# A change to a kernel

A Trainium2 kernel in Tile. Each change is traced through the code before it is run; then its result is given, and at the end why.

## The inputs

From the reference program:

~~~python
kernel_name = 'mk_conv_preact_d4_conv_nchw64_d0df46'
~~~

The reference program's inputs, by name, type and shape:

~~~text
x: float32 [4, 64, 256, 256]
L0_conv_w_in: float32 [384, 64]
L0_conv_w_dw: float32 [384, 1, 3, 3]
L0_conv_fft_filter: float32 [384, 1, 1, 8, 5]
L0_conv_w_out: float32 [64, 192]
L1_conv_kernel: float32 [64, 64, 3, 3]
L2_conv_core: float32 [64, 64, 1, 1]
L2_conv_periphery: float32 [8]
L2_conv_threshold: float32 [1]
L2_conv_scale: float32 [1]
L3_conv_weights1: float32 [64, 64, 16, 16, 2]
L3_conv_weights2: float32 [64, 64, 16, 16, 2]
~~~

## The kernel

This version passes the check below. Parts that the changes do not touch are left out, as marked.

~~~python
from contextlib import ExitStack
from itertools import count
import numpy as np
import concourse.bass as bass
import concourse.tile as tile
from concourse import mybir
from concourse._compat import with_exitstack
F32 = mybir.dt.float32
U32 = mybir.dt.uint32
AF = mybir.ActivationFunctionType
ALU = mybir.AluOpType
PSUM = bass.MemoryType.PSUM
DRAM = bass.MemoryType.DRAM
C = 64
HID = 192
PATCH = 8
# ... lines 17 to 41 left out
def _fno_dft(H, W):
    m = MODES
    kh = np.concatenate([np.arange(m), np.arange(-m, 0)])
    kw = np.arange(m)
    ah = 2 * np.pi * np.outer(np.arange(H), kh) / H
    eh = np.stack([np.cos(ah), -np.sin(ah)], -1).reshape(128, H // 128, 4 * m)
    aw = 2 * np.pi * np.outer(np.arange(W), kw) / W
    cw, sw = np.cos(aw), np.sin(aw)
    ew = np.stack([np.concatenate([cw, -sw], 1), np.concatenate([sw, cw], 1)], 1)
    ew = ew.reshape(W // 128, 128, 2, 2 * m)
    ei = np.stack([np.cos(ah), -np.sin(ah)], 0).transpose(2, 0, 1)
    ei = ei.reshape(2, m, 2, H).transpose(2, 1, 0, 3).reshape(2 * m, 2, H)
    ck = np.where(kw == 0, 1.0, 2.0)[:, None] / (H * W)
    iw = np.concatenate([ck * cw.T, -ck * sw.T], 0)
    return eh, ew, ei, np.concatenate([iw] * 4, 0)
def _constants(H, W):
    eh, ew, ei, iw = _fno_dft(H, W)
# ... lines 59 to 63 left out
    half = np.arange(128) // C
    ones = half[:, None] == half[None, :]
    g32 = (np.arange(128) % 32) // (C // GROUPS)
    avg32 = (g32[:, None] == g32[None, :]) / np.sum(g32 == 0)
    chan = np.arange(128) % C
    sel32 = np.stack([np.arange(128)[:, None] + 32 * k == chan[None, :] for k in range(2)], 1)
    sel32[32:] = False
    out = {
        "c_ident": np.eye(128), "c_avg32": avg32, "c_sel32": sel32, "c_kext": _patch_kernel(), "c_avg": avg, "c_avgp": avgp, "c_avgx": avgx,
        "c_ones": ones, "c_eh": eh, "c_ew": ew, "c_ei": ei, "c_iw": iw,
    }
    return {k: np.ascontiguousarray(v, dtype=np.float32) for k, v in out.items()}
def _layouts(i):
# ... lines 77 to 83 stand in the diff
        "x": a["x"],
        "w_in": a["L0_conv_w_in"][by_block].T,
        "w_dw": a["L0_conv_w_dw"].reshape(2 * HID, 9)[order].reshape(3, 128, 9).transpose(1, 0, 2),
        "filt": a["L0_conv_fft_filter"].reshape(2 * HID, 40)[order].T,
        "w_out": a["L0_conv_w_out"].T[by_class],
        "k3": a["L1_conv_kernel"].transpose(1, 2, 3, 0),
        "core": a["L2_conv_core"].reshape(C, C).T,
        "peri": np.broadcast_to(a["L2_conv_periphery"], (128, 8)),
# ... lines 92 to 98 left out
class _Net:
    def __init__(self, ctx, tc, a):
        self.tc, self.nc, self.a = tc, tc.nc, a
        self.B, _, self.H, self.W = a["x"].shape
        nc = self.nc
        cp = self.cp = ctx.enter_context(tc.tile_pool(name="const", bufs=1))
        self.sp = ctx.enter_context(tc.tile_pool(name="stat", bufs=2))
        dp = ctx.enter_context(tc.tile_pool(name="scratch", bufs=1, space=DRAM))
        self.xs = [
# ... lines 108 to 116 stand in the diff
        self.r = [cp.tile([128, self.B], F32, name=f"r{n}") for n in range(4)]
        self.nb = [cp.tile([128, self.B], F32, name=f"nb{n}") for n in range(4)]
    def load(self, name, pool=None):
        src = self.a[name]
        t = (pool or self.cp).tile(list(src.shape), F32, name=f"sb_{name}")
        self.nc.sync.dma_start(t, src)
        return t
    def after(self, dma, ins):
        why = mybir.DependencyInfo(mybir.DependencyClass.Sync, mybir.DependencyReason.DATA)
        self.tc.add_manual_dep(dma.ins, ins.ins.name, why, reason="pace")
    def slot(self, k, name):
        return self.slots.tile([128, 11, self.W + 2], F32, tag=f"y{k}", name=name)
    def next_norms(self):
        for parts in list(self.norms):
# ... lines 131 to 137 stand in the diff
    def sums_parts(self, n, b, acc, c, size):
        nc, sp = self.nc, self.sp
        def aggregate(mv):
            t = sp.tile([128, 2], F32, tag="sums", name=f"sums{n}_{b}")
            nc.vector.tensor_reduce(t, acc.rearrange("p k s -> p s k"), mybir.AxisListType.X, ALU.add)
            nc.vector.tensor_scalar(t, t, 1.0 / size, None, ALU.mult)
            nc.vector.tensor_copy(mv[:, 0:1], t[:, 0:1])
            d = sp.tile([128, 1], F32, tag="sumd", name=f"sumd{n}_{b}")
# ... lines 146 to 149 left out
    def group_norm_parts(self, n, b, bst, avg=None):
        same, moved = avg or (self.avg, self.avg)
        nc, sp = self.nc, self.sp
        mv = sp.tile([128, 2], F32, tag="mv", name=f"mv{n}_{b}")
        if callable(bst):
            bst(mv)
        else:
            nc.vector.bn_aggr(mv, bst.rearrange("p n s -> p (n s)"))
        yield
        ps = self.small(f"gn{n}_{b}")
        nc.tensor.matmul(ps[:, 0:1], same, mv[:, 0:1], start=True, stop=True)
        if moved is not same:
            nc.tensor.matmul(ps[:, 1:2], moved, mv[:, 0:1], start=True, stop=True)
        gm = sp.tile([128, 1], F32, tag="gm", name=f"gm{n}_{b}")
        nc.vector.tensor_copy(gm, ps[:, 0:1])
        d = sp.tile([128, 1], F32, tag="gd", name=f"gd{n}_{b}")
        nc.vector.tensor_sub(d, mv[:, 0:1], gm)
        q = sp.tile([128, 1], F32, tag="gq", name=f"gq{n}_{b}")
        nc.vector.scalar_tensor_tensor(q, d, d, mv[:, 1:2], ALU.mult, ALU.add)
        if moved is not same:
# ... lines 170 to 173 left out
        v = sp.tile([128, 1], F32, tag="gv", name=f"gvs{n}_{b}")
# ... lines 175 to 178 left out
    def group_norm32_parts(self, n, b, bst):
        nc, sp, avg, sel = self.nc, self.sp, self.avg32, self.sel32
        mv = sp.tile([128, 2, 2], F32, tag="mv2", name=f"mv{n}_{b}")
        for k in range(2):
            nc.vector.bn_aggr(mv[:, k, :], bst[:, k].rearrange("p n s -> p (n s)"))
        yield
        ps = self.small(f"gn{n}_{b}")
        nc.tensor.matmul(ps[:, 0:2], avg, mv[:, :, 0], start=True, stop=True)
        rn = sp.tile([128, 2, 2], F32, tag="rn2", name=f"rn{n}_{b}")
        gm = sp.tile([128, 2], F32, tag="gm2", name=f"gm{n}_{b}")
        nc.vector.tensor_copy(gm, ps[:, 0:2])
        d = sp.tile([128, 2], F32, tag="gd2", name=f"gd{n}_{b}")
# ... lines 191 to 196 left out
        v = sp.tile([128, 2], F32, tag="gv2", name=f"gvs{n}_{b}")
# ... lines 198 to 207 left out
    def normalize(self, dst, src, n, b, p0=0, p1=128):
# ... lines 209 to 211 left out
    def layer0(self, dst):
        with ExitStack() as ctx:
            self._layer0(ctx, dst)
    def _layer0(self, ctx, dst):
        tc, nc, a, B, H, W = self.tc, self.nc, self.a, self.B, self.H, self.W
        pool = lambda name, bufs, **k: ctx.enter_context(tc.tile_pool(name=name, bufs=bufs, **k))
        pp = pool("l0p", 1, space=PSUM)
        turn = count()
        def quad(name):
            return pp.tile([128, 4, 512], F32, tag=f"p{next(turn) % 2}", name=name)
        self.small = lambda name: quad(name)[:, 0, :]
        P = PATCH
        HW2 = W // 2
        NP = H // P
        HC = W // P // 2 + 1
        CW = 2 * HC
        NJ = H // 8
        Q = 32
        NC = 112
        PB = HID // 4
        NR = 11
        L = CW * NR
        NG = PB // 4
        halves = [slice(0, C), slice(C, 128)]
        quarters = [slice(k * Q, (k + 1) * Q) for k in range(4)]
        blocks = [(b, i0) for b in range(B) for i0 in range(-1, NP, NR)]
# ... lines 238 to 244 stand in the diff
        src_t = a["x"].rearrange("b c (j s r) w -> b c j s r w", r=4, s=2)
        def input_stats(t, k, bst):
            tf = t.rearrange("p r w -> p (r w)")
            n = 4 * W // 512
            for i in range(n):
                nc.vector.bn_stats(bst[:, k * n + i, :], tf[:, i * 512 : (i + 1) * 512])
        new_bst0 = lambda b: self.sp.tile([128, NJ * 4 * W // 512, 6], F32, tag="bst0", name=f"bst0_{b}")
        ctx_a = ExitStack()
        p_a = ctx_a.enter_context(tc.tile_pool(name="l0a", bufs=1))
        p_s = ctx_a.enter_context(tc.tile_pool(name="l0as", bufs=7))
        filt, kext = self.load("filt", p_a), self.load("c_kext", p_a)
        wdw = self.load("w_dw", p_a)
        tab = p_a.tile([128, 6, 5, 225], F32, name="tab")
        kx = p_a.tile([128, 17, 17], F32, name="kx")
        def tables(t):
# ... lines 260 to 262 left out
            at = lambda y, x: kx[:, y : y + 15, x : x + 15]
            for y in range(3):
                w = lambda x: wdw[:, t, 3 * y + x : 3 * y + x + 1]
                o = lambda c: tab[:, y, c].rearrange("p (u v) -> p u v", v=15)
                nc.vector.tensor_scalar(o(0), at(y, 0), w(0), None, ALU.mult)
                nc.vector.tensor_scalar(o(1), at(y, 2), w(2), None, ALU.mult)
                nc.vector.scalar_tensor_tensor(o(2), at(y, 1), w(1), o(0), ALU.mult, ALU.add)
                nc.vector.scalar_tensor_tensor(o(3), at(y, 1), w(1), o(1), ALU.mult, ALU.add)
                nc.vector.scalar_tensor_tensor(o(4), at(y, 2), w(2), o(2), ALU.mult, ALU.add)
# ... lines 272 to 275 left out
        ROWS = {"own": {6: 3, 7: 0}, "next": {6: 2, 7: 4}}
        COLS = {"own": {6: 2, 7: 0}, "next": {6: 1, 7: 3}}
        def pieces():
# ... lines 279 to 281 left out
            for base, rk, ck in ((32, "own", "own"), (96, "own", "next"), (112, "next", "own"), (140, "next", "next")):
# ... lines 283 to 293 left out
        def weights(t, copies):
            for hh in range(2):
# ... lines 296 to 305 left out
                    if n == 1:
                        d = d.rearrange("p a b c -> p a (b c)")
                    copies[k % len(copies)](d, s)
                for h in range(2):
                    for k, cols in ((0, [(0, 0, C), (C, 96, NC - C)]), (1, [(0, Q, NC)])):
                        for n0, c0, n in cols:
                            nc.gpsimd.dma_start(
# ... lines 313 to 321 stand in the diff
            (blocks[p][0], blocks[p][1] + t) for t in range(NR + 1) if 0 <= blocks[p][1] + t < NP
        ]
        def load_x(row, p_x=p_x):
            b, i = row
            x0[row] = p_x.tile([128, P, HW2], F32, tag="x", name=f"x0_{b}_{i}")
            for s in range(2):
                nc.sync.dma_start(x0[row][halves[s]], a["x"][b, :, P * i : P * i + P, s * HW2 : (s + 1) * HW2])
        def normalize_x(row):
            b, i = row
            xn = xns[row] = p_xn.tile([128, HW2 // P, P, P], F32, tag="xn", name=f"xn_{b}_{i}")
            self.normalize(
                xn.rearrange("p m r w -> p r m w"), x0.pop(row).rearrange("p r (m w) -> p r m w", w=P), 0, b
            )
        E1, O1, O2, E2 = 0, HC, 1, HC
        def expand(p, kb, t):
            b, i0 = blocks[p]
            ps = quad(f"psu_{p}_{kb}_{t}")
            xn = xns[b, i0 + t]
# ... lines 340 to 361 stand in the diff
                return
            w = wl[j] = p_w.tile([128, 2, 4, NC], F32, tag="w", name=f"w_{j}")
            nc.sync.dma_start(
                w, wts[k // 8][:, :, :, 4 * (k % 8) : 4 * (k % 8) + 4].rearrange("h i k c n -> (h i) k c n")
            )
        UNITS = ((64, 16, 0, 1), (80, 28, 1, 0), (108, 4, 1, 1))
        def cells(h, c, down, right):
            v = u[halves[h], c]
            o, step = (((E1, O1 - E1), (O1, E1 + 1 - O1)), ((E2, O2 - E2), (O2, E2 + 1 - O2)))[h][right]
            return bass.AP(
                tensor=v.tensor, offset=v.offset + down * CW + o, ap=[v.ap[0], [CW, NR], [step, 2], [1, HC]]
            )
        def convolve(p, kb, g):
            ps = quad(f"pc_{p}_{kb}_{g}")
            G = NG * kb + g
            w = wl[p * (HID // 8) + G // 2]
            out = lambda lo, m, k, h: ps[lo : lo + m, 2 * k + h, 0:L].rearrange("p (i x j) -> p i x j", i=NR, x=2)
            for k in range(2):
                for c in range(2):
                    for h in range(2):
                        nc.tensor.matmul(
                            out(C * c, C, k, h), w[halves[h], k, 2 * (G % 2) + c, 0:C], cells(h, 4 * g + 2 * k + c, 0, 0),
                            start=True, stop=False, tile_position=(h * C, c * C), skip_group_check=True,
                        )
            for n, (c0, m, down, right) in enumerate(UNITS):
                for k in range(2):
                    for c in range(2):
                        q = C * c + Q * (1 - k)
                        for h in range(2):
                            nc.tensor.matmul(
                                out(q, m, k, h), w[halves[h], k, 2 * (G % 2) + c, c0 : c0 + m],
                                cells(h, 4 * g + 2 * k + c, down, right),
                                start=False, stop=(n == 2), tile_position=(h * C, q), skip_group_check=True,
                            )
            h = p_h.tile([128, 2, L], F32, tag="h", name=f"h_{p}_{kb}_{g}")
# ... lines 397 to 399 left out
            if p not in gs:
                gs[p] = p_g.tile([2, HID // 2, 2 * Q, L], F32, tag="g", name=f"g_{p}")
            nc.gpsimd.dma_start(gs[p][:, 2 * G : 2 * G + 2].rearrange("k c p l -> (c p) k l"), h)
# ... lines 403 to 408 left out
        def rows_in(p, r):
            b, i0 = blocks[p]
            lo, hi = (max(0, -i0), NR) if r < P - 1 else (0, min(NR, NP - 1 - i0))
            return lo, hi, i0 + lo + (r == P - 1), (r + 1) % P
        def load_g(p, r, half):
            pools, queues = sources[p == NB - 1], (nc.sync, (nc.sync, nc.scalar)[p == NB - 1])
            g1 = pools[0].tile([128, 4, L], F32, tag="g1", name=f"g1_{p}_{r}_{half}")
            g6 = pools[1].tile([128, 2, L], F32, tag="g6", name=f"g6_{p}_{r}_{half}")
            loads[p, r, half] = g1, g6
            q0 = 4 * half
            for x, p0, q, n in planes(r):
                part = lambda lo, m: (max(q, lo), min(q + n, lo + m))
                for k in range(2):
                    at = (x ^ k) * Q + p0 - q
                    lo, hi = part(q0, 4)
                    if lo < hi:
                        queues[k].dma_start(g1[halves[k], lo - q0 : hi - q0], gs[p][k, 0:C, at + lo : at + hi])
                    for s in range(2):
                        lo, hi = part(q0 + 2 * s, 2)
                        if lo < hi:
                            queues[k].dma_start(
                                g6[quarters[2 * s + k], lo - q0 - 2 * s : hi - q0 - 2 * s],
                                gs[p][k, C : HID // 2, at + lo : at + hi],
                            )
        def load_r(p, r):
            lo, hi, j0, rr = rows_in(p, r)
            rt = rts[p, r] = sources[p == NB - 1][2].tile([128, NR, HW2], F32, tag="r", name=f"r_{p}_{r}")[:, 0 : hi - lo]
            for s in range(2):
# ... lines 437 to 454 stand in the diff
                o, d = at(2 * bank), at(2 * bank + 1) - at(2 * bank)
                return bass.AP(
                    tensor=g.tensor, offset=g.offset + lo * CW + o, ap=[g.ap[0], [L + d, 2], [CW, m], [1, 8]]
                )
# ... lines 459 to 485 stand in the diff
                bst1[b] = (self.stats_tile(f"bst1_{b}", 72), count())
            bst, slot = bst1[b]
            for k in range(0, m, 4):
                v = rt[:, k : min(k + 4, m)].rearrange("p i w -> p (i w)")
                nc.vector.bn_stats(bst[:, next(slot), :], v)
            if p % NI == NI - 1 and r == P - 1:
                self.norms.append(self.group_norm_parts(1, b, bst))
            for s in range(2):
                nc.gpsimd.dma_start(xr(dst[b])[rr][:, j0 : j0 + m, s * HW2 : (s + 1) * HW2], rt[halves[s]])
        def load_stats(b, j):
            t = st[b, j] = p_x.tile([128, 4, W], F32, tag="x", name=f"st{b}_{j}")
            for s in range(2):
                nc.sync.dma_start(t[halves[s]], src_t[b, :, j, s])
        def next_stats(b, j):
            if b not in bst0s:
                bst0s[b] = new_bst0(b)
            input_stats(st.pop((b, j)), j, bst0s[b])
            if j == NJ - 1:
                self.norms.append(self.group_norm_parts(0, b, bst0s.pop(b)))
# ... lines 505 to 509 left out
        with ordered:
            bst0 = new_bst0(0)
            flat = a["x"][0].rearrange("c (s h) w -> (c s) (h w)", s=2)
            avgs = [self.load(name, p_a) for name in ("c_avgp", "c_avgx")]
# ... lines 514 to 519 left out
            for s in range(2):
                nc.sync.dma_start(win[halves[s]], a["w_in"].rearrange("c (k n) -> c k n", k=4))
                nc.sync.dma_start(wo6[halves[s]], a["w_out"][128:HID])
            nc.sync.dma_start(wo1, a["w_out"][0:128])
            for k in range(7):
                first_stats(k)
            copies = [nc.scalar.copy, nc.gpsimd.tensor_copy, nc.scalar.copy]
            for k in range(NJ):
                if k % 10 == 0 and k < 30:
                    tables(k // 10)
                    weights(k // 10, copies)
                input_stats(parts.pop(k), k, bst0)
                first_stats(k + 7)
            rows = rows_of(0)
            for row in rows[:7]:
# ... lines 535 to 541 stand in the diff
                normalize_x(row)
            ctx_a.close()
            p_1, p_6 = (pool(n, 2, side="right") for n in ("l0g1", "l0g6"))
            p_r = pool("l0r", 2, side="right")
            ctx_u = ExitStack()
            u = ctx_u.enter_context(tc.tile_pool(name="l0u", bufs=1))
            u = u.tile([128, PB, (NR + 1) * CW + 2], F32, name="u")
            sources = [[p_1, p_6, p_r]]
            rows_u = u[:, :, 0 : (NR + 1) * CW].rearrange("p c (t w) -> p c t w", w=CW)
            lo, hi = halves
            nc.gpsimd.memset(rows_u[lo, :, :, E1], 0.0)
            nc.gpsimd.memset(rows_u[lo, :, :, O1 + HC - 1], 0.0)
            nc.gpsimd.memset(rows_u[hi, :, :, 0], 0.0)
# ... lines 555 to 577 stand in the diff
                    break
                b, i0 = blocks[p]
                rows = rows_of(p)
                after = rows_of(p + 1) if p + 1 < NB else []
                fresh = [row for row in after if row not in xns]
                for t in (0, NR):
                    if not 0 <= i0 + t < NP:
                        nc.gpsimd.memset(rows_u[:, :, t], 0.0)
                nk = [] if b + 1 >= B else list(range(p % NI * NJ // NI, (p % NI + 1) * NJ // NI))
                loaded = []
                for kb in range(4):
# ... lines 589 to 602 stand in the diff
                                if len(loaded) == 2 or not nk:
                                    for k in loaded[: 1 if nk else 2]:
                                        next_stats(b + 1, loaded.pop(0))
                                if nk:
                                    k = nk.pop(0)
                                    load_stats(b + 1, k)
                                    loaded.append(k)
                            if kb == 2 and g == NG - 1:
# ... lines 611 to 617 left out
                for row in rows:
                    if row not in after:
                        xns.pop(row)
    def layer1(self, src, dst):
        with ExitStack() as ctx:
            self._layer1(ctx, src, dst)
    def _layer1(self, ctx, src, dst):
        tc, nc, a, B, H, W = self.tc, self.nc, self.a, self.B, self.H, self.W
        pool = lambda name, bufs, **k: ctx.enter_context(tc.tile_pool(name=name, bufs=bufs, **k))
        cp, p_t = pool("l1c", 1), pool("l1t", 2)
        p_s, p_o, pp = pool("l1s", 2), pool("l1o", 3), pool("l1p", 1, space=PSUM)
        p_i = pool("l1i", 2)
        turn = count()
        def pair(name):
            return pp.tile([128, 2, 512], F32, tag=f"p{next(turn) % 4}", name=name)
# ... lines 633 to 635 left out
        halves = [slice(0, C), slice(C, 128)]
        xns = [self.slot(2, f"xn1_{k}")[:, 0:10] for k in range(2)]
        for t in xns:
            nc.gpsimd.memset(t[:, :, 0 : W + 2 : W1], 0.0)
        its = [(b, r0) for b in range(B) for r0 in range(0, H, 16)]
        NI = len(its)
        xt, ts, ms, sums, outs, acc, folded = ({} for _ in range(7))
        def load(n):
            if n >= NI:
                return
            b, r0 = its[n]
            x = xt[n] = self.slot(n % 2, f"x1_{n}")[:, 0:10, 0:W]
            for s in range(2):
                top = r0 + 8 * s - 1
                i0, i1 = max(0, -top), min(10, H - top)
                nc.sync.dma_start(x[halves[s], i0:i1], src[b][:, top + i0 : top + i1, :])
        for n in range(3):
            load(n)
        wk = cp.tile([128, 3, 3, C], F32, name="wk")
        for s in range(2):
            nc.sync.dma_start(wk[halves[s]], a["k3"])
        gs = [wk[:, 0]] + [cp.tile([128, 3, C], F32, name=f"wg{k}") for k in range(2)] + [wk[:, 2]]
        side = cp.tile([128, 3, C], F32, name="wside")
        nc.vector.tensor_add(side, wk[:, 0], wk[:, 2])
        for g, op in ((gs[1], nc.vector.tensor_add), (gs[2], nc.vector.tensor_sub)):
            op(g, side, wk[:, 1])
            nc.vector.tensor_scalar(g, g, 0.5, None, ALU.mult)
        half = cp.tile([128, C], F32, name="half")
        for s in range(2):
            nc.vector.tensor_scalar(half[halves[s]], self.ident[halves[s], halves[s]], 0.5, None, ALU.mult)
        junk = cp.tile([128, 2, 4, W], F32, name="junk")
        def fold(b):
# ... lines 668 to 672 left out
            nc.vector.scalar_tensor_tensor(w[:, 0], half, t[:, 0:1], gs[1][:, 1], ALU.mult, ALU.add)
            nc.vector.tensor_scalar(w[:, 1], half, t[:, 0:1], None, ALU.mult)
            nc.vector.tensor_sub(w[:, 1], gs[2][:, 1], w[:, 1])
            folded[b] = t[:, 1:2], w
        def normalize(n):
# ... lines 678 to 680 left out
            x, xn = xt.pop(n), xns[n % 2]
            i0, i1 = 0, 10
            if r0 == 0:
                i0 = 1
                fold(b)
                nc.gpsimd.memset(xn[0:C, 0, 1:W1], 0.0)
                self.normalize(xn[C:128, 0, 1:W1], x[C:128, 0], 1, b, C, 128)
            if r0 + 16 == H:
                i1 = 9
                nc.gpsimd.memset(xn[C:128, 9, 1:W1], 0.0)
                self.normalize(xn[0:C, 9, 1:W1], x[0:C, 9], 1, b, 0, C)
            self.normalize(xn[:, i0:i1, 1:W1], x[:, i0:i1], 1, b)
        def transform(n, *which):
            if n >= NI:
                return
            xn = xns[n % 2]
            if n not in ts:
                ts[n] = p_t.tile([128, 4, 4, W + 2], F32, tag="t", name=f"t_{n}")
            d = [xn[:, k : k + 7 : 2] for k in range(4)]
# ... lines 700 to 707 left out
        def product(n, i):
            m = ms[n, i] = pair(f"m{i}_{n}")
            w = [gs[i][:, dx] for dx in range(3)]
            if i in (1, 2):
                w[1] = folded[its[n][0]][1][:, i - 1]
            for dx in range(3):
                for s in range(2):
                    for j in range(2):
                        nc.tensor.matmul(
                            rows2(m)[halves[j], s], w[dx][halves[s]],
                            ts[n][halves[s], i, 2 * j : 2 * j + 2, dx : dx + W],
                            start=(dx == 0), stop=(dx == 2),
                        )
        def fetch(n):
            t = sums[n, 1] = p_s.tile([128, 2, 512], F32, tag="s1", name=f"s1_{n}")
            nc.scalar.activation(t, ms.pop((n, 1)), AF.Identity, bias=folded[its[n][0]][0])
        def middle(n):
            m1, m2 = sums.pop((n, 1)), ms.pop((n, 2))
# ... lines 726 to 728 left out
        def result(n, i):
# ... lines 730 to 732 left out
            nc.vector.tensor_add(
                outs[n][:, :, r : r + 3 : 2], rows2(ms.pop((n, i))), rows2(sums.pop((n, i)))
            )
        def finish(n):
# ... lines 737 to 739 left out
            o = outs.pop(n)
            k = r0 // 16
            if k == 0:
                acc[b] = self.sp.tile([128, H // 16, 2], F32, tag="acc", name=f"acc_{b}")
            nc.scalar.activation(junk, o, AF.Identity, accum_out=acc[b][:, k, 0:1])
            if k == 0:
                acc["c", b] = self.sp.tile([128, 1], F32, tag="accc", name=f"accc_{b}")
# ... lines 747 to 749 left out
            for j in range(2):
                nc.gpsimd.dma_start(v[j], o[halves[j]])
            if r0 + 16 == H:
                self.norms.append(self.sums_parts(2, b, acc.pop(b), acc.pop(("c", b)), H * W // 2))
# ... lines 754 to 757 left out
        ):
# ... lines 759 to 761 left out
            for n in range(NI):
                load(n + 3)
# ... lines 764 to 775 left out
                self.next_norms()
                ts.pop(n)
            finish(NI - 1)
    def layer2(self, src, dst):
        with ExitStack() as ctx:
            self._layer2(ctx, src, dst)
    def _layer2(self, ctx, src, dst):
        tc, nc, a, B, H, W = self.tc, self.nc, self.a, self.B, self.H, self.W
        pool = lambda name, bufs, **k: ctx.enter_context(tc.tile_pool(name=name, bufs=bufs, **k))
        cp, p_q = pool("l2c", 1), pool("l2q", 5)
        p_z, p_m, p_s, p_r = pool("l2z", 1), pool("l2m", 2), pool("l2s", 4), pool("l2r", 3)
        p_d, pp = pool("l2d", 1), pool("l2p", 1, space=PSUM)
        turn = count()
        def pair(name):
            return pp.tile([128, 2, 512], F32, tag=f"p{next(turn) % 4}", name=name)
        self.small = lambda name: pair(name)[:, 0, :]
        rows2 = lambda t: t.rearrange("p z (r w) -> p z r w", r=2)
        Q = 32
        W1 = W + 1
        halves = [slice(0, C), slice(C, 128)]
        quarters = [slice(k * Q, (k + 1) * Q) for k in range(4)]
        z = p_z.tile([128, 2, 10, W + 2], F32, name="z")
        its = [(b, r0) for b in range(B) for r0 in range(0, H, 32)]
        NI = len(its)
        xt, xn, rt, q, masks, sels, po, bst = ({} for _ in range(8))
        def load(n, g, s, ins=None):
            if n >= NI:
                return
            b, r0 = its[n]
            if s == 0:
                xt[n, g] = self.slot(((2 * n + g) % 3) % 2, f"x2_{n}_{g}")[:, 0:10, 0:W]
            top = r0 + 16 * g + 8 * s - 1
            i0, i1 = max(0, -top), min(10, H - top)
            d = nc.sync.dma_start(xt[n, g][halves[s], i0:i1], src[b][:, top + i0 : top + i1, :])
            if ins:
                self.after(d, ins)
        for n, g in ((0, 0), (0, 1), (1, 0)):
            for s in range(2):
                load(n, g, s)
        xns = [self.slot(k, f"xn2_{i}")[:, 0:10] for i, k in enumerate((2, 2, 1))]
        for t in xns + [z[:, 0], z[:, 1]]:
            nc.gpsimd.memset(t[:, :, 0 : W + 2 : W1], 0.0)
        ones = cp.tile([128, Q], F32, name="ones")
        nc.vector.memset(ones, 1.0)
        peri, thr, scl = self.load("peri", cp), self.load("thr", cp), self.load("scl", cp)
        nthr = cp.tile([128, 1], F32, name="nthr")
        nc.vector.tensor_scalar(nthr, thr, -1.0, None, ALU.mult)
        wc = cp.tile([128, C], F32, name="wc")
        for s in range(2):
            nc.sync.dma_start(wc[halves[s]], a["core"])
        eye = cp.tile([128, Q], F32, name="eye2")
        nc.vector.tensor_copy(eye, self.ident[:, 0:Q])
        for k in range(1, 4):
            nc.vector.tensor_add(eye, eye, self.ident[:, k * Q : (k + 1) * Q])
        wp = cp.tile([128, 8, Q], F32, name="wp")
# ... lines 831 to 833 left out
        def outer(t, n, h, j):
            b, r0 = its[n]
            v = t[b].rearrange("(q p) (g x) w -> p g q (x w)", q=2, g=H // 16)
            g0, x0 = r0 // 16, (8 * h + 2 * j) * W
            return v[:, g0 : g0 + 2, :, x0 : x0 + 2 * W]
        def load_r(n, h, g, ins=None):
            if n >= NI:
                return
            if g == 0:
                rt[n, h] = p_r.tile([128, 2, 2, 2 * W], F32, tag="r", name=f"r2_{n}_{h}")
            for j in range(4):
                d = nc.sync.dma_start(rt[n, h][quarters[j], g], outer(src, n, h, j)[:, g])
                if ins:
                    self.after(d, ins)
        def normalize(n, g):
# ... lines 849 to 851 left out
            x = xt.pop((n, g))
            t = xn[n, g] = xns[(2 * n + g) % 3]
# ... lines 854 to 878 left out
        def divergence(n, g, loads={}):
# ... lines 880 to 917 left out
        def tap(ps, w, n, h, dy, dx, **flags):
            for g in range(2):
                for k in range(2):
                    i = 2 * g + k
                    for j in range(4):
                        ins = nc.tensor.matmul(
                            rows2(ps[g])[quarters[j], k], w[quarters[i]],
                            z[quarters[i], h, 2 * j + dy : 2 * j + dy + 2, dx : dx + W],
                            tile_position=(i * Q, j * Q), **flags,
# ... lines 927 to 934 left out
        def periphery(n, h, loads={}):
# ... lines 936 to 966 left out
        ):
# ... lines 968 to 975 left out
            for s in range(2):
                load(1, 1, s)
            for g in range(2):
                load_r(0, 0, g)
                normalize(1, g)
            for n in range(NI):
                centre(n, 0)
                periphery(n, 0, {1: [(load, (n + 2, 0, 0))], 4: [(load, (n + 2, 0, 1))]})
# ... lines 984 to 986 left out
                self.next_norms()
                divergence(n + 1, 0, {0: [(load, (n + 2, 1, 0))], 4: [(load, (n + 2, 1, 1))]})
# ... lines 989 to 991 left out
                self.next_norms()
                centre(n, 1)
                periphery(n, 1, {0: [(load_r, (n, 1, 0))], 3: [(load_r, (n, 1, 1))]})
# ... lines 995 to 999 left out
                self.next_norms()
                convolve(n + 1)
                differ(n + 1, 1, 3)
                divergence(n + 1, 1, {1: [(load_r, (n + 1, 0, 0))], 5: [(load_r, (n + 1, 0, 1))]})
# ... lines 1004 to 1010 left out
                for h in range(2):
                    rt.pop((n, h))
                for g in range(2):
                    masks.pop((n, g), None)
                    xn.pop((n, g), None)
    def layer3(self, src, dst):
        with ExitStack() as ctx:
            self._layer3(ctx, src, dst)
    def _layer3(self, ctx, src, dst):
        tc, nc, a, B, H, W = self.tc, self.nc, self.a, self.B, self.H, self.W
        pool = lambda c, name, bufs, **k: c.enter_context(tc.tile_pool(name=name, bufs=bufs, **k))
        M = MODES
        NH, NW = H // 128, W // 128
        CC, NK = 4, 2
        NX, NY = 8, 5
        turn = count()
        def load(b, c0, name, x=None):
            if x is None:
                k = next(turn) % NX
                if k < 6:
                    x = self.slot(k % 3, name).rearrange("p r w -> p (r w)")[:, 0 : CC * NH * W]
                    x = x.rearrange("p (c n w) -> p c n w", c=CC, n=NH)
                else:
                    x = p_k.tile([128, CC, NH, W], F32, tag="k", name=name)
            nc.sync.dma_start(
                x.rearrange("p c n w -> p c (n w)"),
                src[b][c0 : c0 + CC].rearrange("c (p n) w -> p c (n w)", n=NH),
            )
            return x
        p_k, p_b = pool(ctx, "l3k", NX - 6), pool(ctx, "l3b", 2)
# ... lines 1041 to 1043 left out
        def load_again(i, pool=None):
# ... lines 1045 to 1052 left out
            again[i] = load(b, c0, name, x)
        first = {c0: load(0, c0, f"x3_0_{c0}") for c0 in range(0, NX * CC, CC)}
        cp = pool(ctx, "l3c", 1)
        eh = self.load("c_eh", cp)
        ew = cp.tile([128, NW, 2, 2 * M], F32, name="ew")
        nc.sync.dma_start(ew, a["c_ew"].rearrange("n p r f -> p n r f"))
        ei, iw = self.load("c_ei", cp), self.load("c_iw", cp)
        xm = cp.tile([128, 2, M, M, 2, B], F32, name="xm")
        om = cp.tile([128, M, B, 3, M], F32, name="om")
        halves = [slice(0, C), slice(C, 128)]
        with ExitStack() as c2:
            p_w = pool(c2, "l3w", 2)
# ... lines 1065 to 1069 left out
            def load_w(k0):
                wt = wts[k0] = p_w.tile([128, 2, NK, M * C], F32, tag="w", name=f"wt_{k0}")
                nc.sync.dma_start(wt, a["wf"][:, :, k0 : k0 + NK])
            NG = C // CC
            ahs, ms, xws = {}, {}, {}
            ah_of = lambda b, n: ahs[b][n].rearrange("p (s g k r) c -> p g r k s c", s=2, g=4, k=4)
            def along_h(b, c0):
                x = first.pop(c0, None) if b == 0 else None
                x = xs[b, c0] = x or load(b, c0, f"x3_{b}_{c0}")
                ps = ps_a.tile([128, 2, W], F32, tag="a", name=f"psa_{b}_{c0}")
                for n in range(NH):
                    for j in range(2):
                        nc.tensor.matmul(
                            ps[halves[j]], eh[:, n, :], x[:, 2 * j : 2 * j + 2, n, :],
# ... lines 1084 to 1086 left out
                nc.scalar.copy(m, ps)
            def turned(b, c0):
                if c0 == 0:
                    ahs[b] = [p_b.tile([128, 4 * M, C], F32, tag="b", name=f"ah_{b}_{n}") for n in range(NW)]
                m = ms.pop((b, c0))
                pt = ps_t.tile([128, NW, 2, 2, 4 * M], F32, tag="t", name=f"psat_{b}_{c0}")
                for n in range(NW):
                    for k in range(2):
                        nc.tensor.transpose(
                            pt[:, n, k].rearrange("p j f -> p (j f)"), m[:, k, n * 128 : (n + 1) * 128], self.ident
# ... lines 1097 to 1101 left out
                if c0 % 16 == 0:
                    self.next_norms()
            def along_w(b):
                psx = ps_x.tile([128, 4, 128], F32, tag="x", name=f"psx_{b}")
                for n in range(NW):
                    for ri in range(2):
                        for g in range(4):
                            nc.tensor.matmul(
# ... lines 1110 to 1112 left out
                                tile_position=(0, 32 * g),
                            )
                xw = xws[b] = p_a.tile([128, 4, 128], F32, tag="m", name=f"xw_{b}")
                nc.scalar.copy(xw, psx)
            def spread(b):
                ahs.pop(b)
                xw = xws.pop(b)
                pxt = ps_x.tile([128, 2, 4, 4, 2 * M], F32, tag="xt", name=f"psxt_{b}")
                for s in range(2):
                    for k in range(4):
                        for h in halves:
                            nc.tensor.matmul(
                                pxt[h, s, :, k], xw[:, k, s * C : (s + 1) * C], self.ident, start=True, stop=True
                            )
                r, nb = self.r[3][:, b : b + 1], self.nb[3][:, b : b + 1]
                up, low = halves
# ... lines 1129 to 1134 left out
                for k, h in enumerate(halves):
                    dc = xm[h, 0, 0, 0, k, b : b + 1]
                    nc.vector.scalar_tensor_tensor(dc, nb[h], float(H * W), dc, ALU.mult, ALU.add)
# ... lines 1138 to 1142 left out
            ):
                for i in range(len(groups) + 2):
                    if i < len(groups):
                        along_h(*groups[i])
                    b, k = divmod(i - 1, NG)
# ... lines 1148 to 1153 left out
                    if i % NG == NG - 1 and i // NG in (1, 2):
                        load_w((i // NG - 1) * NK)
                for i in range(NX, NX + 4):
                    load_again(i)
            for k0 in range(0, M, NK):
                if k0 + NK < M and k0 > 0:
                    load_w(k0 + NK)
# ... lines 1161 to 1163 left out
                for k in range(NK):
                    for kw in range(M):
                        for s in range(2):
                            nc.tensor.matmul(
                                ps[halves[s], k, kw].rearrange("p r b -> p (r b)"),
# ... lines 1169 to 1171 left out
                for k in range(NK):
                    nc.scalar.copy(om[:, :, :, 0:2, k0 + k], ps[:, k].rearrange("p w r b -> p w b r"))
                    nc.vector.tensor_scalar(om[:, :, :, 2, k0 + k], ps[:, k, :, 0, :], -1.0, None, ALU.mult)
        with ExitStack() as c2:
# ... lines 1176 to 1179 left out
            def modes(b):
                tm = p_tm.tile([2 * M, 128, 2, M], F32, tag="t", name=f"tm_{b}")
                for ri in range(2):
                    for k0 in range(0, M, 4):
                        ps = ps_t.tile([2 * M, 4, 128], F32, tag="t", name=f"pst_{b}_{ri}_{k0}")
                        for k in range(4):
                            nc.tensor.transpose(ps[:, k, :], om[:, k0 + k, b, ri : ri + 2].rearrange("p r k -> p (r k)"), self.ident)
# ... lines 1187 to 1190 left out
            for i, (b, c0) in enumerate(parts):
# ... lines 1192 to 1196 left out
                else:
                    if i not in again:
                        load_again(i, p_x2)
                    x = again.pop(i)
                for o0 in range(c0, c0 + CC, 4):
                    psz = ps_z.tile([128, H], F32, tag="z", name=f"psz_{b}_{o0}")
# ... lines 1203 to 1208 left out
                    nc.scalar.copy(z.rearrange("p n h -> p h n"), psz.rearrange("p (h n) -> p h n", n=NH))
                    for o in range(4):
                        q = slice(32 * o, 32 * o + 32)
                        psy = ps_y.tile([128, NH, W], F32, tag="y", name=f"psy3_{b}_{o0}_{o}")
                        for n in range(NH):
                            nc.tensor.matmul(
                                psy[:, n, :], z[q, n], iw[q, :], start=True, stop=True,
                                tile_position=(32 * o, 0),
                            )
                        xo = x[:, o0 - c0 + o]
                        nc.vector.tensor_add(xo, xo, psy)
                nc.gpsimd.dma_start(
                    dst[b, c0 : c0 + CC].rearrange("c (p n) w -> p c (n w)", n=NH),
                    x.rearrange("p c n w -> p c (n w)"),
                )
@with_exitstack
def kernel_body(ctx: ExitStack, tc: tile.TileContext, a, out):
# ... lines 1226 to 1231 stand in the diff
    net.layer3(x3, out)
def kernel(**inputs):
    import concourse.bacc as bacc
    from concourse.bass_utils import run_bass_kernel_spmd
    B, _, H, W = inputs["x"].shape
    data = {**_layouts(inputs), **_constants(H, W)}
    nc = bacc.Bacc("TRN2", target_bir_lowering=False, num_devices=1)
# ... lines 1239 to 1242 left out
    out = nc.dram_tensor("out_0_dram", (B, C, H, W), F32, kind="ExternalOutput").ap()
# ... lines 1244 to 1247 left out
~~~

## The check

Each version is built for the chip and then run in the instruction-level simulator with its race detector on. The run must end, and the outputs must be finite and agree with the reference within bounds. A version can fail by a data race, a semaphore race, a deadlock, NaN or inf, wrong values, a read of memory that it has not written, or a refusal by the build. The simulator fills memory that was never written with NaN and refuses most reads of bytes that still belong to an earlier tile. Tile gives a tile its slot at its first write; tiles of one tag take their slots in the order in which the code first writes them, while other ready work may be reordered; a deadlock over slots is found when the kernel is built.

## Change 1, to the kernel above

~~~diff
--- before.py
+++ after.py
@@ -77,7 +77,7 @@
     turn = np.arange(HID).reshape(-1, 2, 2).transpose(1, 0, 2).reshape(2, 3, 32)
     order = np.stack([turn, HID + turn]).transpose(2, 0, 1, 3).ravel()
     n = HID // 4
-    by_block = np.concatenate([np.r_[k : k + n, HID + k : HID + k + n, k : k + n] for k in range(0, HID, n)])
+    by_block = np.concatenate([np.r_[k : k + n, HID + k : HID + k + n] for k in range(0, HID, n)])
     by_class = np.concatenate([turn[:, 0:2].ravel(), turn[:, 2].ravel()])
     a = {k: np.asarray(v) for k, v in i.items()}
     out = {
@@ -108,9 +108,7 @@
             [dp.tile([C, self.H, self.W], F32, tag=f"x{n}_{b}", name=f"x{n}_{b}") for b in range(self.B)]
             for n in (1, 2, 3)
         ]
-        self.ident = self.load("c_ident")
         self.avg = self.load("c_avg")
-        self.avg32, self.sel32 = self.load("c_avg32"), self.load("c_sel32")
         self.norms = []
         self.mhalf = cp.tile([128, 1], F32, name="mhalf")
         nc.vector.memset(self.mhalf, -0.5)
@@ -131,7 +129,7 @@
             if next(parts, self) is self:
                 self.norms.remove(parts)
     def stats_tile(self, name, n):
-        return self.sp.tile([128, self.H // 2, 6], F32, tag="bst", name=name)[:, 0:n]
+        return self.sp.tile([128, 72, 6], F32, tag="bst", name=name)[:, 0:n]
     def group_norm(self, *args):
         for _ in self.group_norm_parts(*args):
             pass
@@ -238,7 +236,7 @@
         NB, NI = len(blocks), len(blocks) // B
         cp = pool("l0c", 1)
         p_xn, p_x = pool("l0xn", NR + 1), pool("l0x", 4)
-        p_w, p_h = pool("l0w", 3), pool("l0h", 4)
+        p_w, p_h = pool("l0w", 4), pool("l0h", 4)
         dr = ctx.enter_context(tc.tile_pool(name="l0d", bufs=1, space=DRAM))
         p_g = ctx.enter_context(tc.tile_pool(name="l0g", bufs=2, space=DRAM))
         wts = [dr.tile([2, 64, 2, Q, NC], F32, name=f"wt{t}") for t in range(HID // C)]
@@ -313,9 +311,9 @@
                                 wts[t][h, 32 * hh : 32 * hh + 32, k, :, n0 : n0 + n].rearrange("i c n -> c i n"),
                                 T[quarters[2 * h + k], :, :, c0 : c0 + n].rearrange("p a b n -> p (a b) n"),
                             )
-        xns, x0, wl, st, gs, bst0s, bst1, loads, rts = ({} for _ in range(9))
+        xns, x0, wl, st, gs, bst0s, bst1, loads, rts, pos = ({} for _ in range(10))
         xr = lambda v: v.rearrange("c (i r) w -> r c i w", r=P)
-        win = cp.tile([128, 4, 3 * PB], F32, name="win")
+        win = cp.tile([128, 4, 2 * PB], F32, name="win")
         wo1 = cp.tile([128, C], F32, name="wo1")
         wo6 = cp.tile([128, C], F32, name="wo6")
         rows_of = lambda p: [
@@ -340,22 +338,18 @@
             for k in range(2):
                 for m in range(4):
                     for s in range(2):
-                        for odd in range(2):
-                            nc.tensor.matmul(
-                                ps[halves[1 - odd], 2 * s + k, 2 * PB * m : 2 * PB * (m + 1)],
-                                xn[halves[s], 2 * (4 * k + m) + odd].rearrange("p r w -> p (r w)"),
-                                win[halves[s], kb, PB * (1 - odd) : PB * (3 - odd)], start=True, stop=True,
-                            )
+                        nc.tensor.matmul(
+                            ps[:, 2 * s + k, 2 * PB * m : 2 * PB * (m + 1)],
+                            xn[halves[s], 2 * (4 * k + m) : 2 * (4 * k + m) + 2].rearrange("p n r w -> p (n r w)"),
+                            win[halves[s], kb], start=True, stop=True,
+                        )
             v = ps[:, :, 0 : 8 * PB].rearrange("p s (m c) -> p c s m", m=4)
-            n = 4 * 4
-            at = lambda h, o: u[h, :, t * CW + o : t * CW + o + n].rearrange("p c (s m) -> p c s m", s=4)
-            first, second = v[:, 0:PB], v[:, PB : 2 * PB]
-            nc.scalar.copy(at(slice(0, 128), 1), first)
+            at = lambda h, o: u[h, :, t * CW + o : t * CW + o + 16].rearrange("p c (s m) -> p c s m", s=4)
             lo, hi = halves
-            k = PB * 7 // 12
-            nc.scalar.copy(at(hi, E2 + 1)[:, 0:k], second[lo, 0:k])
-            nc.vector.tensor_copy(at(lo, O1), second[hi])
-            nc.vector.tensor_copy(at(hi, E2 + 1)[:, k:], second[lo, k:])
+            nc.scalar.copy(at(lo, O1), v[lo, 0:PB])
+            nc.vector.tensor_copy(at(lo, E1 + 1), v[hi, 0:PB])
+            nc.scalar.copy(at(hi, O2), v[lo, PB:])
+            nc.vector.tensor_copy(at(hi, E2 + 1), v[hi, PB:])
         def load_w(j):
             p, k = divmod(j, HID // 8)
             if p >= NB:
@@ -437,18 +431,18 @@
                 nc.sync.dma_start(
                     rt[halves[s]], xr(a["x"][blocks[p][0]])[rr][:, j0 : j0 + hi - lo, s * HW2 : (s + 1) * HW2]
                 )
-        def load_unit(p, r):
-            if p < 0 or p >= NB:
-                return
-            load_r(p, r)
-            for half in range(2):
+        def load_half(p, r, half):
+            if 0 <= p < NB and r < P:
+                if half == 0:
+                    load_r(p, r)
                 load_g(p, r, half)
-        def project(p, r):
+        def project(p, r, half):
             b, i0 = blocks[p]
             lo, hi, j0, rr = rows_in(p, r)
             m = hi - lo
-            po = quad(f"po_{p}_{r}")
-            rt = rts.pop((p, r))
+            if half == 0:
+                pos[p, r] = quad(f"po_{p}_{r}")
+            po, rt = pos[p, r], rts[p, r]
             n = m * 16
             def moving(g, bank, s, x):
                 at = lambda q: (O1 + 8 * s, E1 + 1 + 8 * s)[x] if q < 7 else (E1 + 8 * s, O1 + 8 * s)[x]
@@ -459,27 +453,31 @@
             out = lambda bank, s, x: po[halves[s], bank, 0 : 2 * n].rearrange(
                 "p (q i j x) -> p x q i j", q=2, i=m, x=2
             )[:, x]
-            for half in range(2):
-                g1, g6 = loads.pop((p, r, half))
+            g1, g6 = loads.pop((p, r, half))
+            for k in range(2):
+                for x in range(2):
+                    for s in range(2):
+                        nc.tensor.matmul(
+                            out(2 * half + k, s, x), wo1, moving(g1[:, 2 * k], 2 * half + k, s, x),
+                            start=(x == 0), stop=False, skip_group_check=True,
+                        )
+            for x in range(2):
                 for k in range(2):
-                    for x in range(2):
-                        for s in range(2):
-                            nc.tensor.matmul(
-                                out(2 * half + k, s, x), wo1, moving(g1[:, 2 * k], 2 * half + k, s, x),
-                                start=(x == 0), stop=False, skip_group_check=True,
-                            )
-                for x in range(2):
-                    for k in range(2):
-                        for s in range(2):
-                            nc.tensor.matmul(
-                                out(2 * half + k, s, x), wo6[halves[k]],
-                                moving(g6[halves[k], 0], 2 * half + k, s, x),
-                                start=False, stop=True, tile_position=(k * C, s * C), skip_group_check=True,
-                            )
+                    for s in range(2):
+                        nc.tensor.matmul(
+                            out(2 * half + k, s, x), wo6[halves[k]],
+                            moving(g6[halves[k], 0], 2 * half + k, s, x),
+                            start=False, stop=True, tile_position=(k * C, s * C), skip_group_check=True,
+                        )
             rv = rt.rearrange("p i (j w) -> p w (i j)", w=P)
             pv = po[:, :, 0 : 2 * n].rearrange("p b (k n) -> p b k n", k=2)
-            v = rv[:, 1:7].rearrange("p (b k) n -> p b k n", k=2)
-            nc.vector.tensor_add(v, v, pv[:, 0:3])
+            if half == 0:
+                v = rv[:, 1:5].rearrange("p (b k) n -> p b k n", k=2)
+                nc.vector.tensor_add(v, v, pv[:, 0:2])
+                return
+            next(turn)
+            v = rv[:, 5:7]
+            nc.vector.tensor_add(v, v, pv[:, 2])
             v = bass.AP(tensor=rv.tensor, offset=rv.offset + 7, ap=[rv.ap[0], [-7, 2], rv.ap[2]])
             nc.vector.tensor_add(v, v, pv[:, 3])
             if b not in bst1:
@@ -535,7 +533,7 @@
                 load_x(row, p_s)
             for row in rows[7:11]:
                 load_x(row)
-            for j in range(2):
+            for j in range(3):
                 load_w(j)
             self.group_norm(0, 0, bst0, avgs)
             for k, row in enumerate(rows):
@@ -555,23 +553,22 @@
             nc.gpsimd.memset(rows_u[hi, :, :, E2], 0.0)
             nc.gpsimd.memset(u[:, :, (NR + 1) * CW :], 0.0)
             for p in range(NB + 1):
-                units = iter(range(P if p > 0 else 0))
+                units = iter([(r, half) for r in range(P) for half in range(2)] if p > 0 else [])
                 ahead = 1
                 if p == NB:
                     ctx_u.close()
                     sources.append([pool("l0g1e", 6), pool("l0g6e", 6), pool("l0re", 3)])
                     ahead = 3
                 for r in range(ahead):
-                    load_unit(p - 1, r)
+                    for half in range(2):
+                        load_half(p - 1, r, half)
                 def unit():
-                    r = next(units, None)
-                    if r is None:
-                        return
-                    project(p - 1, r)
-                    if r + ahead < P:
-                        load_unit(p - 1, r + ahead)
+                    at = next(units, None)
+                    if at:
+                        project(p - 1, *at)
+                        load_half(p - 1, at[0] + ahead, at[1])
                 if p == NB:
-                    for r in range(P):
+                    for k in range(2 * P):
                         unit()
                     while self.norms:
                         self.next_norms()
@@ -589,14 +586,16 @@
                     for t in range(NR + 1):
                         if 0 <= i0 + t < NP:
                             expand(p, kb, t)
-                    unit()
+                        if t in ((8, 9) if kb == 0 else (4, 5, 10, 11)):
+                            unit()
                     for g in range(NG):
                         G = NG * kb + g
                         if g % 2 == 0:
-                            load_w(p * (HID // 8) + G // 2 + 2)
+                            load_w(p * (HID // 8) + G // 2 + 3)
                         convolve(p, kb, g)
-                        self.next_norms()
-                        if g == NG // 2:
+                        if g < NG - 1:
+                            self.next_norms()
+                        if kb == 0 and g in (5, 6):
                             unit()
                         if kb < 3:
                             if g % 3 == 0:
@@ -1226,6 +1225,8 @@
     net = _Net(ctx, tc, a)
     x1, x2, x3 = net.xs
     net.layer0(x1)
+    late = ctx.enter_context(tc.tile_pool(name="late", bufs=1))
+    net.ident, net.avg32, net.sel32 = (net.load(name, late) for name in ("c_ident", "c_avg32", "c_sel32"))
     net.slots = ctx.enter_context(tc.tile_pool(name="slot", bufs=2))
     net.layer1(x1, x2)
     net.layer2(x2, x3)
~~~

### Trace

1. Hunks in order.
- `by_block`: 96 rows per block instead of 144.
- `__init__`: the loads of `ident`, `avg32` and `sel32` leave; they return in a pool `late` after `layer0`.
- `stats_tile`: 72 rows instead of `H // 2`.
- `p_w`: 4 buffers instead of 3; the load distance goes from 2 to 3.
- A dictionary `pos`; `win` becomes `[128, 4, 2 * PB]`.
- `expand`: one 128-column matmul per (k, m, s) and four copies into `u`.
- `load_half` and `project(p, r, half)` split a unit; `po` (PSUM tag p0 or p1) stays open over two calls; an extra `next(turn)`.
- `unit` is called twice as often, at new places; `next_norms` is skipped at g = 11.

2. Sizes. `[128, 2, 512]` split by r=2 gives W = 256, and H = 256 fits the layout. HID = 192, PB = 48, HC = 17, CW = 34, NP = 32, `blocks` start at -1, 10, 21, so NI = 3.

3. Does `w_in` still fit `win`? `by_block` has 4 × 96 = 384 entries; "c (k n) -> c k n" with k=4 gives n = 96 = 2·PB. It fits.

4. Does `expand` put each pixel in its old place? Old: the lower half held odd blocks as [A, B], the upper half even blocks as [B, A]. Offset 1 took lower A (odd) and upper B (even); O1 = 17 on `lo` took even A; E2+1 = 18 on `hi` took odd B. New: the stationary `xn[halves[s], 2j : 2j + 2]` as "p (n r w)" is contiguous, 128 columns, so lower = even, upper = odd, each [A, B]. `at(lo, O1)` gets even A, `at(lo, E1 + 1)` odd A, `at(hi, O2)` even B at 1, `at(hi, E2 + 1)` odd B at 18. All four match. Both sides are [64, 48, 4, 4]. The zero columns 0 and 33 of `lo`, 0 and 17 of `hi` are not touched.

5. Is the matmul legal? K = 64 from partition 0 or 64, M = 128, N = 96; bank columns reach 384 of 512. Row tile s=0 writes banks 0 and 1, s=1 banks 2 and 3, so the two row tiles never share a bank, which is the case the Trainium skill's PSUM page warns of as a collision. Each matmul is a whole group, so a cleared bit loses no sum. The copies read PSUM from ACT and DVE on different quadrants, and Tile orders same-bank pairs of engines anyway.

6. `stats_tile` at 72: per block and r, m is 10 or 11, so three `bn_stats` each; 3 blocks × 8 r × 3 = 72 slots, the `bst1` request. Layer 2's request is left out; 64·65536/128/512 = 64 chunks per batch entry would fit. Layer 1 uses `acc`. Nothing printed asks for more than 72.

7. Weight tiles: at group G the load is j+3, with j, j+1, j+2 live; the fourth slot held j-1, whose `convolve` calls came earlier. The start loads 0, 1, 2, all from `wts[0]`, after the weights are made. `p >= NB` returns at the end. Space in layer 0: +3584 for `w`, -768 for `win`, -1536 for three constants, -2·56·24 = -2688 for statistics: less than before.

8. Is `ident`, `avg32` or `sel32` needed in layer 0? Printed layer 0 code uses `self.avg` and `c_avgp`/`c_avgx` through `group_norm_parts`; `ident` is first read at `half` in layer 1. Some weight lines are left out. `late` opens on the outer `ctx` after layer 0's pools have closed and loads before layer 1.

9. How many unit calls fall in one p? kb 0: t = 8, 9, then g = 5, 6, four calls; kb 1 to 3: t = 4, 5, 10, 11, twelve. That is 16 = 2·P, the length of `units`. `if at:` holds for (0, 0), a non-empty tuple. Half 0 and half 1 always pair up: (8,9), (5,6), (4,5), (10,11).

10. Can another quad claim `po`'s tag while it is open? At t=8, `po` takes tag x; `expand` at t=9 takes 1-x; half 1 follows. The same for 4/5. For 10/11 with i0 = 21, t=11 is row 32 and `expand` is skipped, so nothing comes between. At g=6, `convolve` takes 1-x, and then `next_norms` runs before `unit`; a `small` there would take x while half 1 is still to come.

11. So are norms pending at kb=0, g=6? Norm 1 is appended by r=7 half 1, at kb=3, t=11. Norm 0 of b+1 comes when j = 31: for p%3 = 2, `nk` has 11 entries, g%3==0 gives 12 visits over kb 0 to 2, the twelfth (kb=2, g=9) drains the last two. Norm 0 is then advanced at kb=2, g=10 and kb=3, g=0 to 10, and norm 1 at kb=3, g=0 to 10, eleven or more times each, against one printed yield. `self.norms` is empty at kb=0, so no third quad comes between.

12. Does skipping g=11 delay `r[0]` past its reader? Norm 0's first part runs at kb=2, g=10; the part that takes `small` now at kb=3, g=0 instead of kb=2, g=11. The place of the fresh `normalize_x` calls is left out (lines 611 to 617). At kb=2 the 11 rows of the last block fill 11 of 12 `xn` slots, which speaks for normalizing in kb=3, but those lines are unseen.

13. Slots of the loads. Steady, ahead 1: `g1` order (0,0), (0,1), (1,0) with 2 buffers; (1,0) comes after `project(0,0)`. `r` with 2 buffers: r=2 is loaded after `project(1,0)`, past `project(0,1)`. Tail, ahead 3, `r` with 3 buffers: r=3 is loaded after `project(0,0)` while `project(0,1)` still uses rt0. Its sync DMA waits for rt0's release; `project(0,1)` needs only (0,1) loads issued before and a gpsimd store, so the wait ends. `rts` is not popped, so half 1 finds its entry.

14. Does half by half cover the same sums? Half 0 fills banks 0 and 1, read into `rv[:, 1:5]` as [p, 2, 2, n]; half 1 fills 2 and 3, read into `rv[:, 5:7]` from `pv[:, 2]`, then columns 7 and 0 from `pv[:, 3]`. `start=(x == 0)` clears only its own bank, so bank 0 and 1 results survive. The early return skips statistics and the store until half 1. In the tail, `next(turn)` makes every `po` take one tag; this only serializes.

15. Weighing. The riskiest new access is `po` held open across other quads; the pairing of calls with one quad between, and norms drained by kb=3, close it. What remains is the unseen lines of step 12 and the unseen layer 2 request. No printed line leads to a failure, so the version is expected to pass.

Verdict before the run: it passes the check (chance of passing: 86 in 100).

### Result

The version passed the check.

## Why change 1 passed

A near version deadlocked:

~~~text
DeadlockException: Deadlock detected!
Tile psu_1_1_11_4750 (needed by I-4751, InstMatmult from kernel.py::341) is waiting for a slot of tag 'p0' of pool 'l0p' (bufs=1); all of that tag's slots are held by po_0_3_4700.
Tile g1_0_4_1_4794 (needed by I-4796, InstDMACopy from kernel.py::419) is waiting for a slot of tag 'g1' of pool 'l0g1' (bufs=2); all of that tag's slots are held by g1_0_3_1_4606, g1_0_4_0_4721.
If the tiles on a line above must be live at the same time, raise bufs= for their tag or give some of them another tag.
  line 1244, in kernel: with tile.TileContext(nc) as tc:
~~~

From that version to this one:

~~~diff
--- before.py
+++ after.py
@@ -476,4 +476,5 @@
                 nc.vector.tensor_add(v, v, pv[:, 0:2])
                 return
+            next(turn)
             v = rv[:, 5:7]
             nc.vector.tensor_add(v, v, pv[:, 2])
@@ -586,5 +587,5 @@
                         if 0 <= i0 + t < NP:
                             expand(p, kb, t)
-                        if t in ((8, 9) if kb == 0 else (4, 5, 9, 11)):
+                        if t in ((8, 9) if kb == 0 else (4, 5, 10, 11)):
                             unit()
                     for g in range(NG):
@@ -593,5 +594,5 @@
                             load_w(p * (HID // 8) + G // 2 + 3)
                         convolve(p, kb, g)
-                        if 2 <= g < 10:
+                        if g < NG - 1:
                             self.next_norms()
                         if kb == 0 and g in (5, 6):
~~~

The place most easily broken is `pos[p, r] = quad(...)`: `po` now stays open from half 0 to half 1, while `quad` alternates two tags of one buffer each. At most one other quad may fall between the halves.

The line that keeps this is `(8, 9) if kb == 0 else (4, 5, 10, 11)`. After half 0 at t = 10, `expand` at t = 11 takes the other tag, and half 1 follows.

The near version had `(4, 5, 9, 11)`. In its p = 1, kb = 1, `po_0_3` opens after `expand` at t = 9, t = 10 takes the other tag, and `psu_1_1_11` asks for po's own tag before the call that writes half 1. The message says so: it waits for 'p0', held by `po_0_3_4700`. `g1_0_4_1` waiting on `g1_0_3_1` is the same unwritten half 1. That half 1 cannot pass the blocked matmul is likely; no line prints it.

The rule, one buffer per tag and first writes in code order, comes from the text of the check and the message. `next(turn)` and `g < NG - 1` also differ, but the message does not call for them. `next(turn)` moves the quad after half 1 off po's tag, except where no quad falls between the halves: when t = 11 is skipped, and in the tail.

The trace in hindsight. Step 10 decided it: it counted one quad between the halves of every pair, and none for 10/11 when `i0` is 21. Step 11 closed the remaining way in, a `small` at kb = 0, g = 6: the last block's `nk` has 11 entries, twelve visits drain it at kb = 2, g = 9, and the norm then has twelve advances before the next p. One figure is false: step 7 counts 1536 bytes for the three constants, but `sel32` is stacked to [128, 2, 128], so they free 2048 bytes per partition; the step's conclusion, less than before, still holds.

Steps 6 and 12 rested on left-out lines (layer 2's statistics request, the place of the fresh `normalize_x`), and step 11's count of yields on printed ones only. The pass settles that none of these breaks the build or the simulated run. It settles nothing about a chip.

To carry over. When a PSUM tile taken from two alternating one-buffer tags is kept open across calls, count the quads first written between its opening and its last use at each call site, skipped rows and norm tiles included; a second one asks for the open tile's slot.
